# A change to a kernel

A Trainium2 kernel in raw Bass. Each change is traced through the code before it is run; then its result is given, and at the end why.

## The inputs

The reference program's inputs, by name, type and shape:

~~~text
x: float32 [4, 96, 64, 64]
L0_conv_ln_g: float32 [2, 96]
L0_conv_ln_b: float32 [2, 96]
L0_conv_in_w: float32 [2, 96, 384]
L0_conv_conv_w: float32 [2, 192, 4]
L0_conv_conv_b: float32 [2, 192]
L0_conv_xproj_w: float32 [2, 192, 38]
L0_conv_dt_w: float32 [2, 6, 192]
L0_conv_dt_b: float32 [2, 192]
L0_conv_A_log: float32 [2, 192, 16]
L0_conv_Dp: float32 [2, 192]
L0_conv_out_w: float32 [2, 192, 96]
L0_conv_gp_w: float32 [96, 96]
L0_conv_gp_b: float32 [96]
L0_conv_fus_w: float32 [96, 192]
L0_conv_fus_b: float32 [96]
L0_conv_bn_g: float32 [96]
L0_conv_bn_b: float32 [96]
L1_conv_in_w_a: float32 [192, 96]
L1_conv_conv_w_a: float32 [96, 1, 3, 3]
L1_conv_conv_b_a: float32 [96]
L1_conv_xproj_w_a: float32 [4, 22, 96]
L1_conv_dt_w_a: float32 [4, 96, 6]
L1_conv_dt_b_a: float32 [4, 96]
L1_conv_A_logs_a: float32 [384, 8]
L1_conv_Ds_a: float32 [384]
L1_conv_ln_g_a: float32 [96]
L1_conv_ln_b_a: float32 [96]
L1_conv_out_w_a: float32 [96, 96]
L1_conv_in_w_b: float32 [192, 96]
L1_conv_conv_w_b: float32 [96, 1, 3, 3]
L1_conv_conv_b_b: float32 [96]
L1_conv_xproj_w_b: float32 [4, 22, 96]
L1_conv_dt_w_b: float32 [4, 96, 6]
L1_conv_dt_b_b: float32 [4, 96]
L1_conv_A_logs_b: float32 [384, 8]
L1_conv_Ds_b: float32 [384]
L1_conv_ln_g_b: float32 [96]
L1_conv_ln_b_b: float32 [96]
L1_conv_out_w_b: float32 [96, 96]
L2_attn_w1: float32 [192, 96]
L2_attn_bn1_gamma: float32 [192]
L2_attn_bn1_beta: float32 [192]
L2_attn_bn1_mean: float32 [192]
L2_attn_bn1_var: float32 [192]
L2_attn_r: float32 [192, 192]
L2_attn_i: float32 [192, 192]
L2_attn_rb: float32 [192]
L2_attn_ib: float32 [192]
L2_attn_w2: float32 [96, 192]
L2_attn_bn2_gamma: float32 [96]
L2_attn_bn2_beta: float32 [96]
L2_attn_bn2_mean: float32 [96]
L2_attn_bn2_var: float32 [96]
L2_ffn_W1: float32 [384, 96]
L2_ffn_b1: float32 [384]
L2_ffn_W2: float32 [96, 384]
L2_ffn_b2: float32 [96]
L3_attn_Wqkv: float32 [96, 288]
L3_attn_bqkv: float32 [288]
L3_attn_Wff: float32 [96, 96]
L3_attn_bff: float32 [96]
L3_ffn_W1: float32 [384, 96]
L3_ffn_b1: float32 [384]
L3_ffn_W2: float32 [96, 384]
L3_ffn_b2: float32 [96]
~~~

## The kernel

This version passes the check below. Parts that the changes do not touch are left out, as marked.

~~~python
from contextlib import ExitStack
import numpy as np
import concourse.bass as bass
from concourse import mybir
F32 = mybir.dt.float32
BF16 = mybir.dt.bfloat16
F16 = mybir.dt.float16
F8 = mybir.dt.float8e5
ALU = mybir.AluOpType
ACT = mybir.ActivationFunctionType
C = 96
B = 4
HW = 64
L = HW * HW
T = 512
UNITS = B * L // T
EXP_LN = "natural_log_exp_and_others"
def wait(eng, semaphore, value):
    if isinstance(value, int) and value <= 0:
        return
    eng.wait_ge(semaphore, value)
class Phase:
    def __init__(self, nc, ctx, name):
        self.nc, self.ctx, self.name = nc, ctx, name
    def sb(self, name, shape, dt=F32):
        return self.ctx.enter_context(self.nc.sbuf_tensor(f"{self.name}_{name}", shape, dt))
    def ps(self, name, shape=(128, T), dt=F32):
        return self.ctx.enter_context(self.nc.psum_tensor(f"{self.name}_{name}", list(shape), dt))
    def sem(self, name):
        return self.nc.alloc_semaphore(f"{self.name}_{name}")
def mamba_phase(nc, name, x_layers, bc_rows, delta_rows, weights):
# ... lines 32 to 46 left out
    with nc.cleanup_on_exit(), ExitStack() as ctx:
# ... lines 48 to 90 left out
        s_w, s_w1, s_wconv1 = p.sem("w"), p.sem("w1"), p.sem("wconv1")
# ... lines 92 to 99 left out
        s_ln, s_rstd, s_xh, s_h, s_tail = p.sem("ln"), p.sem("rstd"), p.sem("xh"), p.sem("h"), p.sem("tail")
        s_before = p.sem("before")
# ... lines 102 to 133 left out
        def _(sp):
            def load_weights(lay, done, shared):
                w = weights[lay]
                for dst, src in ((w_in[lay], "in_w"), (w_conv[lay], "taps"), (conv_b[lay], "conv_b"), (dt_b[lay], "dt_b"),
                                 (skip[lay], "skip"), (ln_g[lay], "ln_g"), (ln_b[lay], "ln_b"), (x_dt[lay], "x_dt"),
                                 (w_dt[lay], "w_dt"), (w_out[lay], "w_out"), (a_neg[lay], "a_log")) + shared:
                    sp.dma_start(dst[:], w[src]).then_inc(done, 16)
# ... lines 141 to 199 left out
        def _(pe):
            pe.wait_ge(s_w, 16 * NW)
# ... lines 202 to 318 left out
        def _(act):
            act.wait_ge(s_w, 16 * NW)
            nc.scalar.preload_act_table_set(EXP_LN)
            def layer_weights(lay):
# ... lines 323 to 328 left out
                for half in range(2):
                    act.wait_ge(s_wd_ps, 2 * lay + half + 1)
                    nc.scalar.activation(w_proj[lay][:, half, 0:2 * C], y[:, 0:2 * C], ACT.Copy).then_inc(s_wd, 1)
# ... lines 332 to 334 left out
            def rsqrt(m):
                act.wait_ge(s_var, m + 1)
                wait(act, s_xh, m)
# ... lines 338 to 340 left out
            def affine(lay, m):
# ... lines 342 to 345 left out
                act.wait_ge(s_xh, m + 1)
# ... lines 347 to 350 left out
            def to_raw(lay, m, j):
# ... lines 352 to 356 left out
                else:
                    nc.scalar.activation(raw[:, j], pre[3 - j][0:C], ACT.Copy).then_inc(s_raw, 1)
# ... lines 359 to 375 left out
            def copy_bc(m):
# ... lines 377 to 379 left out
                nc.scalar.activation(bc[:], pre[0][C:C + 2 * N], ACT.Copy).then_inc(s_bc, 1)
            def square(m):
                act.wait_ge(s_mean, m + 1)
                wait(act, s_var, m)
                wait(act, s_xh, m)
                nc.scalar.activation(xm[:], pre[0][0:C], ACT.Copy).then_inc(s_xm, 1)
                nc.scalar.activation(sq[:], pre[0][0:C], ACT.Square).then_inc(s_sq, 1)
            def evict_y(n, half):
                act.wait_ge(s_red, 2 * QUADS * n + QUADS * (half + 1))
                wait(act, s_out, n)
                nc.scalar.activation(ysk[:, half], y[:], ACT.Copy).then_inc(s_ysk, 1)
            def evict_out(n):
                act.wait_ge(s_out, n + 1)
                wait(act, s_store, 16 * n)
                nc.scalar.activation(xo[:], out_ps[:], ACT.Copy).then_inc(s_xo, 1)
# ... lines 395 to 457 left out
        def _(dve):
# ... lines 459 to 463 left out
            dve.wait_ge(s_w, 16 * NW)
# ... lines 465 to 472 left out
            def times_b(n, v, g):
# ... lines 474 to 479 left out
                nc.vector.tensor_tensor(dbx_bank(g)[:], u_rep[b % 2][:], BC_rep[:, v, i], ALU.mult).then_inc(s_dbx, 1)
# ... lines 481 to 504 left out
        def _(pool):
            pool.wait_ge(s_set, 3)
            def normalise(m):
# ... lines 508 to 510 left out
                pool.tensor_tensor(xh[:], xm[:], rstd[:], ALU.mult).then_inc(s_xh, 1)
            def add_softplus(m, v, half):
                pool.wait_ge(s_sp, 2 * m + half + 1)
                wait(pool, s_delta_out[half], 16 * m)
                pool.tensor_tensor(delta[:, half], sp_relu[:, half], sp_ln[:, half], ALU.add).then_inc(s_delta[half], 1)
            def input_times_delta(m, v):
# ... lines 517 to 519 left out
                pool.tensor_tensor(du[:, v], delta[:], xc[:, v], ALU.mult).then_inc(s_du, 1)
            def gate(n, u, half):
                pool.wait_ge(s_ysk, 2 * n + half + 1)
                pool.tensor_tensor(ysk[:, half], ysk[:, half], sz[:, u, half], ALU.mult).then_inc(s_yg, 1)
            def body(n, u, lays):
                prev, _, nxt, ahead, _ = lays
                has_next, has_ahead = nxt is not None, ahead is not None
                for s in range(G):
# ... lines 528 to 532 left out
                    pool.tensor_tensor(prod[:, (G * u + s) % RING_P], hs[:, s % RING_H], BC_rep[:, u, QUADS + s % QUADS],
                                       ALU.mult).then_inc(s_prod, 1)
# ... lines 535 to 559 left out
def fusion_phase(nc, name, x_orig, mamba, x_res, x_norm, w):
    CH = L // T
    P2 = HW + 2
    with nc.cleanup_on_exit(), ExitStack() as ctx:
# ... lines 564 to 595 left out
        s_w, s_x0, s_m, s_eps = p.sem("w"), [p.sem(f"x0{b}") for b in range(B)], [p.sem(f"m{b}") for b in range(B)], p.sem("eps")
# ... lines 597 to 601 left out
        s_aff, s_res, s_gst, s_chain, s_g_ps, s_gln, s_grs, s_gsh = (
            p.sem("aff"), p.sem("res"), p.sem("gst"), p.sem("chain"), p.sem("g_ps"), p.sem("gln"),
            p.sem("grs"), p.sem("gsh"))
        s_norm, s_frame, s_out, s_zero = p.sem("norm"), [p.sem(f"frame{k}") for k in range(2)], p.sem("out"), p.sem("zero")
        block = ctx.enter_context(nc.Block())
        @block.sync
        def _(sp):
            for dst, src in ((gp_w, "gp_w"), (fus_m, "fus_m"), (fus_g, "fus_g"), (cols, "cols"), (groups, "groups")):
                sp.dma_start(dst[:], w[src]).then_inc(s_w, 16)
# ... lines 611 to 615 left out
            for b in range(B):
                sp.wait_ge(s_res, b + 1)
# ... lines 618 to 625 left out
        def _(pe):
            pe.wait_ge(s_w, 80)
# ... lines 628 to 642 left out
        def _(act):
            nc.scalar.preload_act_table_set(EXP_LN)
            act.wait_ge(s_w, 80)
# ... lines 646 to 678 left out
        def _(dve):
# ... lines 680 to 690 left out
            dve.wait_ge(s_w, 80)
            nc.vector.tensor_tensor(scale[:], rs[:], cols[:, 2:3], ALU.mult).then_inc(s_scale, 1)
            dve.wait_ge(s_scale, 1)
            dve.wait_ge(s_bn, 1)
            nc.vector.tensor_tensor(tmp[:], bn[:, 0:1], scale[:], ALU.mult).then_inc(s_scale, 1)
            dve.wait_ge(s_scale, 2)
            nc.vector.tensor_tensor(shift[:], cols[:, 3:4], tmp[:], ALU.subtract).then_inc(s_shift, 1)
            for b in range(B):
                dve.wait_ge(s_aff, b + 1)
                nc.vector.tensor_tensor(ob[:, b], ob[:, b], x0[:, b], ALU.add).then_inc(s_res, 1)
                dve.wait_ge(s_res, b + 1)
# ... lines 702 to 706 left out
            nc.vector.tensor_tensor(gm2[:], gmv[:, :, 0], gmv[:, :, 0], ALU.mult).then_inc(s_chain, 1)
            dve.wait_ge(s_chain, 1)
            nc.vector.tensor_tensor(gsq[:], gm2[:], gmv[:, :, 1], ALU.add).then_inc(s_chain, 1)
# ... lines 710 to 712 left out
            nc.vector.tensor_tensor(gm2[:], gneg[:], gneg[:], ALU.mult).then_inc(s_scale, 1)
# ... lines 714 to 716 left out
            nc.vector.scalar_tensor_tensor(gsh[:], gneg[:], -1.0, grs[:], op0=ALU.mult, op1=ALU.mult).then_inc(s_gsh, 1)
def ss2d_phase(nc, name, frames_io, x_out, proj_rows, weights, residual):
# ... lines 719 to 725 left out
    CH = L // T
# ... lines 727 to 735 left out
    with nc.cleanup_on_exit(), ExitStack() as ctx:
# ... lines 737 to 773 left out
        s_w, s_set, s_wconv, s_wd_ps, s_wd, s_aexp, s_a = (
# ... lines 775 to 784 left out
        s_mean, s_xm, s_sq, s_var, s_ln, s_rstd, s_xh, s_yn = (
# ... lines 786 to 837 left out
        def _(sp):
            def load_weights(lay, done, shared):
                w = weights[lay]
                for dst, src in ((w_in[lay], "in_w"), (taps[lay], "taps"), (cols[lay], "cols"), (dt_b[lay], "dt_b"),
                                 (ds_k[lay], "ds"), (x_dt[lay], "x_dt"), (w_dt[lay], "w_dt"), (w_out[lay], "w_out"),
                                 (a_neg[lay], "a_log")) + shared:
                    sp.dma_start(dst[:], w[src]).then_inc(done, 16)
# ... lines 845 to 857 left out
            def load_out(at_res):
                sp.dma_start(xres, residual.rearrange("c b t -> c (b t)")[:, bass.ds(at_res, T)]).then_inc(s_xres, 16)
# ... lines 860 to 947 left out
        def _(pe):
            pe.wait_ge(s_w, 16 * NW)
# ... lines 950 to 1099 left out
        def _(act):
            act.wait_ge(s_w, 16 * NW)
            nc.scalar.preload_act_table_set(EXP_LN)
            def state_weights(lay):
# ... lines 1104 to 1106 left out
                for k in range(D):
                    act.wait_ge(s_wd_ps, D * lay + k + 1)
                    nc.scalar.activation(w_proj[lay][:, k, 0:C], y[:, 0:C], ACT.Copy).then_inc(s_wd, 1)
# ... lines 1110 to 1119 left out
            def copy_z(f):
                act.wait_ge(s_z, f + 1)
                wait(act, s_yg, f)
                nc.scalar.activation(zraw[:], pre[1][0:C], ACT.Copy).then_inc(s_zr, 1)
# ... lines 1124 to 1138 left out
            def copy_bc(j, k):
                act.wait_ge(s_dd, j + 1)
                wait(act, s_prod, G * (j - D + 1))
                nc.scalar.activation(dbc[C:C + 2 * N, k % 2], pre[0][C:C + 2 * N], ACT.Copy).then_inc(s_bc, 1)
            def square(f):
                act.wait_ge(s_mean, f + 1)
                wait(act, s_out, f)
                wait(act, s_xh, f)
                nc.scalar.activation(xm[:], pre[1][0:C], ACT.Copy).then_inc(s_xm, 1)
                nc.scalar.activation(sq[:], pre[1][0:C], ACT.Square).then_inc(s_sq, 1)
            def evict_out(f, lay):
                act.wait_ge(s_out, f + 1)
                wait(act, s_store, 16 * f)
                if lay == 0:
                    nc.scalar.activation(xo[:, :, 1:HW + 1], split(pre[1][0:C]), ACT.Copy).then_inc(s_xo, 1)
                else:
                    nc.scalar.activation(xres, pre[1][0:C], ACT.Copy).then_inc(s_xo, 1)
# ... lines 1156 to 1160 left out
            def affine(f, lay):
                act.wait_ge(s_xh, f + 1)
# ... lines 1163 to 1250 left out
            def last_rsqrt(e):
                act.wait_ge(s_ln, TAIL + e + 1)
                if e >= 3:
                    act.wait_ge(s_xh, TAIL + e - 2)
                nc.scalar.activation(rstds[:, e % 3], lnvs[:, e % 2], ACT.Exp, scale=-0.5).then_inc(s_rstd, 1)
            def last_affine(e):
                act.wait_ge(s_xh, TAIL + e + 1)
# ... lines 1258 to 1263 left out
        def _(dve):
# ... lines 1265 to 1269 left out
            dve.wait_ge(s_w, 16 * NW)
# ... lines 1271 to 1288 left out
            def accumulate(j, k, image, r, started):
# ... lines 1290 to 1293 left out
                nc.vector.tensor_tensor(Yv, Yv, split(y[:]), ALU.add).then_inc(s_acc, 1)
            def finish(f, bank, e):
# ... lines 1296 to 1298 left out
                nc.vector.tensor_tensor(xm[:], bank[0:C], residuals[e % 4], ALU.add).then_inc(s_xo, 1)
            def body(n, lay, conv, out, nxt_lay):
# ... lines 1301 to 1309 left out
                for k in range(D):
                    j = D * n + k
                    for s in range(G):
# ... lines 1313 to 1322 left out
                        nc.vector.tensor_tensor_scan(hs[:, (G * k + s) % RING_H][:, way], dA[:, (2 * k + s) % 4][:, way],
                                                     (dbx_even[(BLOCKS * k + s // 2) % 2], u_rep[s // 2])[s % 2][:, way], carry[:, bass.ds(at + G * k + s, 1)],
                                                     op0=ALU.mult, op1=ALU.add).then_inc(s_scan, 1)
# ... lines 1326 to 1335 left out
            def last_centre(e):
                dve.wait_ge(s_mean, TAIL + e + 1)
                if e >= 4:
                    dve.wait_ge(s_xh, TAIL + e - 3)
# ... lines 1340 to 1342 left out
            def last_normalise(e):
# ... lines 1344 to 1346 left out
                nc.vector.tensor_tensor(xhs[:, e % 4], xms[:, e % 4], rstds[:, e % 3], ALU.mult).then_inc(s_xh, 1)
# ... lines 1348 to 1350 left out
        def _(pool):
            pool.wait_ge(s_set, 3)
            pool.wait_ge(s_wconv, 1)
            def add_softplus(j, slot):
# ... lines 1355 to 1357 left out
                pool.tensor_tensor(dbc[0:C, slot % 2], dbc[0:C, slot % 2], sp_ln[:], ALU.add).then_inc(s_delta, 1)
# ... lines 1359 to 1365 left out
            def normalise(f):
                pool.wait_ge(s_xm, f + 1)
                pool.wait_ge(s_rstd, f + 1)
                pool.tensor_tensor(xm[:], xm[:], sq[:], ALU.mult).then_inc(s_xh, 1)
            def gate(f):
                pool.wait_ge(s_yn, f + 1)
                pool.wait_ge(s_sz, f + 1)
                pool.tensor_tensor(xm[:], xm[:], zraw[:], ALU.mult).then_inc(s_yg, 1)
# ... lines 1374 to 1403 left out
            for e in range(CH):
# ... lines 1405 to 1408 left out
                pool.tensor_tensor(ygs[:, e % 4], yns[:, e % 4], szs[:, e], ALU.mult).then_inc(s_yg, 1)
RING = 4
# ... lines 1411 to 1424 left out
class TokenNorm:
    RING = 6
    def __init__(self, p, x, out, head, vars_=2):
        self.nc, self.x, self.out, self.HEAD, self.vars = p.nc, x, out, head, vars_
# ... lines 1429 to 1439 left out
        self.s_ln, self.s_rstd, self.s_xh = p.sem("ln"), p.sem("rstd"), p.sem("xh")
# ... lines 1441 to 1443 left out
    def later_loads(self, sp, source, first, end=B):
# ... lines 1445 to 1449 left out
    def average(self, pe, t):
        nc = self.nc
        if t < UNITS:
            if t == 0:
                pe.wait_ge(self.s_set, 2)
                pe.wait_ge(self.s_x[0], 16)
            elif t == 2:
                pe.wait_ge(self.s_x[1], 16)
            elif t % (L // T) == 0:
                pe.wait_ge(self.s_x[t // (L // T) + 1], 16)
            wait(pe, self.s_xm, t - 1)
            nc.tensor.matmul(self.mean[t % 2][0:C], self.mean_w[:], self.x[:, t * T:t * T + T],
                             start=True, stop=True).then_inc(self.s_mean, 1)
    def variance(self, pe, t):
        nc = self.nc
        n = t - 2
        if 0 <= n < UNITS:
            pe.wait_ge(self.s_sq, n + 1)
            wait(pe, self.s_ln, n - self.vars + 1)
            nc.tensor.matmul(self.var[n % self.vars][0:C], self.mean_w[:], self.sq[:, n % 3], start=True, stop=True
                             ).then_inc(self.s_var, 1)
# ... lines 1471 to 1473 left out
    def square(self, act, t):
# ... lines 1475 to 1477 left out
        if t < UNITS:
            act.wait_ge(self.s_xm, t + 1)
            wait(act, self.s_var, t - 2)
            nc.scalar.activation(self.sq[:, t % 3], self.xm[:, t % self.RING], ACT.Square).then_inc(self.s_sq, 1)
    def deviation(self, act, t):
        nc = self.nc
        n = t - 3
        if 0 <= n < UNITS:
# ... lines 1486 to 1490 left out
            wait(act, self.s_xh, n - 2)
            nc.scalar.activation(self.rstd[:, n % 3], self.lnv[:, n % 2], ACT.Exp, scale=-0.5
                                 ).then_inc(self.s_rstd, 1)
    def vector(self, dve, t):
# ... lines 1495 to 1499 left out
        if t < UNITS:
            dve.wait_ge(self.s_mean, t + 1)
            wait(dve, self.s_xh, t - self.RING + 1)
            wait(dve, self.s_sq, t - self.RING + 1)
            nc.vector.tensor_tensor(self.xm[:, t % self.RING], self.x[:, t * T:t * T + T], self.mean[t % 2][0:C], ALU.subtract
                                    ).then_inc(self.s_xm, 1)
        n = t - 4
        if 0 <= n < UNITS:
            dve.wait_ge(self.s_rstd, n + 1)
            nc.vector.tensor_tensor(self.out(n), self.xm[:, n % self.RING], self.rstd[:, n % 3], ALU.mult
                                    ).then_inc(self.s_xh, 1)
def ffn_phase(nc, name, x_in, x_out, w):
# ... lines 1512 to 1521 left out
    with nc.cleanup_on_exit(), ExitStack() as ctx:
# ... lines 1523 to 1546 left out
        mean_ps, var_ps = p.ps("mean_ps"), p.ps("var_ps")
        hid = [p.ps(f"hid{k}") for k in range(HB)]
        out = [p.ps(f"out{k}") for k in range(2)]
        s_w, s_wq, s_bq, s_set = p.sem("w"), p.sem("wq"), p.sem("bq"), p.sem("set")
# ... lines 1551 to 1553 left out
        s_hid, s_sum, s_act = p.sem("hid"), p.sem("sum"), p.sem("act")
        s_h8, s_out, s_o16, s_y16, s_res, s_store = (
# ... lines 1556 to 1558 left out
        def _(sp):
            sp.dma_start(x[:, 0:L], x_in(0)).then_inc(s_x[0], 16)
            for dst, src in ((w1, "w1"), (w2, "w2"), (b1, "b1"), (b2, "b2")):
                sp.dma_start(dst[:], w[src]).then_inc(s_w, 16)
            for b in range(1, B):
                sp.dma_start(x[:, b * L:b * L + L], x_in(b)).then_inc(s_x[b], 16)
            for b in range(B):
                sp.wait_ge(s_res, (b + 1) * PER)
# ... lines 1567 to 1569 left out
        def _(pe):
# ... lines 1571 to 1580 left out
            def hidden(n):
                pe.wait_ge(s_x8, n + 1)
                for j in range(J):
                    k = J * n + j
                    wait(pe, s_sum, k - HB + 1)
                    nc.tensor.matmul(hid[k % HB][:], w1q[:, 128 * j:128 * j + 128], x8[:, n % 2],
                                     start=True, stop=True).then_inc(s_hid, 1)
            def output(n):
                pe.wait_ge(s_h8, n + 1)
                wait(pe, s_o16, n - 1)
                for j in range(J):
                    last = nc.tensor.matmul(out[n % 2][0:C], w2q[:, j], h8[:, n % 2, j],
                                            start=(j == 0), stop=(j == J - 1))
                last.then_inc(s_out, 1)
            pe.wait_ge(s_set, 2)
            pe.wait_ge(s_wq, 2)
            staggered(((0, mean), (3, var), (7, hidden), (10, output)))
        @block.scalar
        def _(act):
# ... lines 1600 to 1607 left out
            def relu(n):
                wait(act, s_h8, n - 1)
                for j in range(J):
                    act.wait_ge(s_sum, J * n + j + 1)
                    nc.scalar.activation(act16[:, n % 2, j], sum16[:, n % 2, j], ACT.Relu, bias=b1f[:, j:j + 1]
                                         ).then_inc(s_act, 1)
            def round_out(n):
                act.wait_ge(s_out, n + 1)
                wait(act, s_y16, n - 1)
                nc.scalar.activation(out16[:, n % 2], out[n % 2][0:C], ACT.Copy).then_inc(s_o16, 1)
            def add_bias(n):
                act.wait_ge(s_o16, n + 1)
                wait(act, s_res, n - 1)
# ... lines 1621 to 1626 left out
        def _(dve):
# ... lines 1628 to 1633 left out
            def round_sums(n):
                for j in range(J):
# ... lines 1636 to 1638 left out
                    nc.vector.tensor_copy(sum16[:, n % 2, j], hid[k % HB][:]).then_inc(s_sum, 1)
# ... lines 1640 to 1645 left out
            dve.wait_ge(s_w, 64)
            nc.vector.tensor_copy(w1q[:], w1[:], saturate=False).then_inc(s_wq, 1)
            nc.vector.tensor_copy(w2q[:], w2[:], saturate=False).then_inc(s_wq, 1)
            nc.vector.tensor_copy(b1q[:], b1[:], saturate=False)
            nc.vector.tensor_copy(b2q[:], b2[:], saturate=False).then_inc(s_wq, 1)
            dve.wait_ge(s_wq, 3)
            nc.vector.tensor_copy(b1f[:], b1q[:]).then_inc(s_bq, 1)
            nc.vector.tensor_copy(b2f[:], b2q[:]).then_inc(s_bq, 1)
            staggered(((0, centre), (7, round_sums), (9, narrow)))
        @block.gpsimd
        def _(pool):
            def square(n):
                pool.wait_ge(s_xm, n + 1)
                wait(pool, s_var, n - 2)
                pool.tensor_tensor(sq[:, n % 3], xm[:, n % RING_X], xm[:, n % RING_X], ALU.mult).then_inc(s_sq, 1)
            def normalise(n):
                pool.wait_ge(s_rstd, n + 1)
                wait(pool, s_hid, J * (n - 1))
                pool.tensor_tensor(x8[:, n % 2], xm[:, n % RING_X], rstd[:, n % 2], ALU.mult, saturate=False
                                   ).then_inc(s_x8, 1)
            def add(n):
                pool.wait_ge(s_y16, n + 1)
                xs = x[:, n * T:n * T + T]
                pool.tensor_tensor(xs, xs, y16[:, n % 2], ALU.add).then_inc(s_res, 1)
# ... lines 1670 to 1697 stand in the diff
        @block.sync
# ... lines 1699 to 1708 stand in the diff
                sp.dma_start(x_out(b), x[:, b * L:b * L + L]).then_inc(s_store, 16)
            sp.wait_ge(s_store, 16 * B)
        @block.gpsimd
# ... lines 1712 to 1791 stand in the diff
def dft_constants():
    def root(turns):
        a = 2 * np.pi * (turns % L) / L
        return np.cos(a), np.sin(a)
    i = np.arange(HW)
    r, s = root(-HW * i[:, None] * i[None, :])
    f1 = np.stack([np.stack([r, s], -1), np.stack([-s, r], -1)]).reshape(2 * HW, 2 * HW) / HW
    n2, k1, k2 = i[:, None, None], i[None, :, None], i[None, None, :]
    r, s = root(-n2 * (k1 + HW * k2))
    mk = np.stack([np.stack([r, s], 2), np.stack([-s, r], 2)]).reshape(2 * HW, HW, 2 * HW)
    r, s = root(HW * i[:, None] * i[None, :])
    fa = np.stack([np.stack([r, s], -1), np.stack([-s, r], -1)]).reshape(2 * HW, 2 * HW)
    k1, n2, n1 = i[:, None, None], i[None, :, None], i[None, None, :]
    r, s = root(k1 * (n2 + HW * n1))
    gn = np.concatenate([r, -s]) / HW
    return {k: v.astype(np.float32) for k, v in (("f1", f1), ("mk", mk), ("fa", fa), ("gn", gn))}
class Transform:
    PAIRS = NC8 // 2
    COLS = NC8 * HID2
    OUTS = COLS // T
    def __init__(self, p, fixed, target):
# ... lines 1813 to 1815 left out
        self.first = [p.ps(f"first{k}") for k in range(2)]
        self.second = [p.ps(f"second{k}") for k in range(2)]
        self.s_first, self.s_mid = p.sem("first"), p.sem("mid")
        self.s_second, self.s_res = p.sem("second"), p.sem("res")
# ... lines 1820 to 1823 left out
    def tensor(self, pe, ready, products, between=lambda c: None):
# ... lines 1825 to 1831 left out
        def second(c):
            pe.wait_ge(self.s_mid, self.PAIRS * (c + 1))
            for k in range(self.OUTS):
                n = self.OUTS * c + k
                wait(pe, self.s_res, n - 1)
# ... lines 1837 to 1845 left out
    def scalar(self, act, between=lambda c: None):
        for n in range(self.OUTS * CHUNKS):
# ... lines 1848 to 1852 left out
            self.nc.scalar.activation(self.res[:, c % 2, k * T:k * T + T], self.second[n % 2][:], ACT.Copy
                                      ).then_inc(self.s_res, 1)
# ... lines 1855 to 1863 left out
    def store(self, sp, c):
        sp.wait_ge(self.s_res, self.OUTS * (c + 1))
# ... lines 1866 to 1870 left out
def fourier_in_phase(nc, name, x_in, scratch, w):
    with nc.cleanup_on_exit(), ExitStack() as ctx:
        p = Phase(nc, ctx, name)
        x = p.sb("x", [C, B * L])
        xn = p.sb("xn", [C + 1, B * L])
# ... lines 1876 to 1887 left out
        norm = TokenNorm(p, x, lambda n: xn[0:C, bass.ds(n * T, T)], 12)
        dft = Transform(p, f1, lambda c: scratch[c // NC8][:, c % NC8 * NC8:(c % NC8 + 1) * NC8])
        s_w, s_eps, s_ones = p.sem("w"), p.sem("epsset"), p.sem("ones")
# ... lines 1891 to 1894 left out
        def _(sp):
            loads = ((w1, "w1"), (gamma, "gamma"), (var, "var"), (beta, "beta"), (factor, "factor"),
                     (impulse, "impulse"), (f1, "f1"))
            norm.first_load(sp, x_in)
            norm.later_loads(sp, x_in, 1, 2)
            for dst, src in loads:
                sp.dma_start(dst[:], w[src]).then_inc(s_w, 16)
            norm.later_loads(sp, x_in, 2)
# ... lines 1903 to 1906 left out
        def _(pool):
            pool.memset(xn[C:C + 1], 1.0).then_inc(s_ones, 1)
        @block.tensor
        def _(pe):
            for t in range(norm.HEAD):
                norm.tensor(pe, t)
            pe.wait_ge(s_ones, 1)
            pe.wait_ge(s_w, 16 * 7)
            pe.wait_ge(s_w1a, 2)
            def products(c, j, bank):
                b, n2 = c // NC8, c % NC8 * NC8 + 2 * j
                for k in range(2):
                    tokens = xn[:, b * L + n2 + k:(b + 1) * L:HW]
# ... lines 1920 to 1922 left out
            def ready(c):
                if c % NC8 == 0:
                    pe.wait_ge(norm.s_xh, L // T * (c // NC8 + 1))
            dft.tensor(pe, ready, products, lambda c: norm.tensor(pe, norm.HEAD + c))
        @block.scalar
        def _(act):
            nc.scalar.preload_act_table_set(EXP_LN)
            for t in range(norm.HEAD - 2):
                norm.scalar(act, t)
            act.wait_ge(s_w, 16 * 7)
# ... lines 1933 to 1936 left out
            for t in range(norm.HEAD - 2, norm.HEAD):
                norm.scalar(act, t)
            dft.scalar(act, lambda c: norm.scalar(act, norm.HEAD + c))
        @block.vector
        def _(dve):
            nc.vector.memset(eps[:], 1e-5).then_inc(s_eps, 1)
            for t in range(norm.HEAD - 1):
                norm.vector(dve, t)
            dve.wait_ge(s_w, 16 * 7)
            dve.wait_ge(s_rs, 1)
            nc.vector.tensor_tensor(scale[:], gamma[:], rs[:], ALU.mult).then_inc(s_scale, 1)
            dve.wait_ge(s_scale, 1)
            nc.vector.tensor_tensor(w1a[:], w1[:], scale[:], ALU.mult).then_inc(s_w1a, 1)
            dve.wait_ge(s_w1a, 1)
            nc.vector.tensor_tensor(w1a[C:C + 1], beta[C:C + 1], w1a[C:C + 1], ALU.subtract).then_inc(s_w1a, 1)
            norm.vector(dve, norm.HEAD - 1)
            def middle(pair, place, bank):
                first_of_image = pair % (HW // 2) == 0
                nc.vector.scalar_tensor_tensor(place[0:HW], bank[0:HW], 0.0, factor[:, 0], op0=ALU.max, op1=ALU.mult
                                               ).then_inc(s_real, 1)
                nc.vector.scalar_tensor_tensor(place[HW:2 * HW], bank[0:HW], 0.0, factor[:, 1], op0=ALU.max,
                                               op1=ALU.mult).then_inc(s_bare if first_of_image else dft.s_mid, 1)
                if first_of_image:
                    dve.wait_ge(s_real, pair + 1)
                    dve.wait_ge(s_bare, pair // (HW // 2) + 1)
                    nc.vector.scalar_tensor_tensor(place[:, 0:HID2], impulse[:], float(HW), place[:, 0:HID2],
                                                   op0=ALU.mult, op1=ALU.add).then_inc(dft.s_mid, 1)
            dft.vector(dve, middle, lambda c: norm.vector(dve, norm.HEAD + c))
def fourier_mid_phase(nc, name, spectrum, scratch, w):
    RING = 3
    PAIRS = NC8 // 2
    with nc.cleanup_on_exit(), ExitStack() as ctx:
# ... lines 1969 to 1972 left out
        src = p.sb("src", [128, RING, NC8, HID2])
# ... lines 1974 to 1976 left out
        first = [p.ps(f"first{k}") for k in range(4)]
        z_ps = [p.ps(f"z{k}") for k in range(2)]
        second = [p.ps(f"second{k}") for k in range(2)]
        s_w = p.sem("w")
        s_in = [p.sem(f"in{k}") for k in range(RING)]
        s_first, s_mid, s_zps, s_z, s_second, s_res = (p.sem("first"), p.sem("mid"), p.sem("zps"), p.sem("z"),
# ... lines 1983 to 1986 left out
        def _(sp):
            def load(c):
                b, kc = divmod(c, NC8)
                wait(sp, s_first, PAIRS * (c - RING + 1))
                part = spectrum[b].rearrange("(k r) n h -> k (r n) h", r=2)
                sp.dma_start(src[:, c % RING], part[kc * NC8:(kc + 1) * NC8].rearrange("k p h -> p k h")
                             ).then_inc(s_in[c % RING], 16)
            sp.dma_start(mk[:, 0:NC8], w["mk"][:, 0:NC8]).then_inc(s_w, 16)
            load(0)
            sp.dma_start(fa[:], w["fa"]).then_inc(s_w, 16)
            sp.dma_start(w2[:], w["w2"]).then_inc(s_w, 16)
            sp.dma_start(mk[:, NC8:HW], w["mk"][:, NC8:HW]).then_inc(s_w, 16)
            load(1)
            load(2)
            for c in range(CHUNKS):
                if c + RING < CHUNKS:
                    load(c + RING)
                sp.wait_ge(s_res, 2 * c + 2)
# ... lines 2005 to 2009 left out
        def _(pe):
            def spectra(c, j):
                n = PAIRS * c + j
                if j == 0:
                    pe.wait_ge(s_in[c % RING], 16 * (c // RING + 1))
# ... lines 2015 to 2031 left out
            def transform(c, a):
                n = 2 * c + a
                pe.wait_ge(s_z, n + 1)
                wait(pe, s_res, n - 1)
                nc.tensor.matmul(second[a][:, 0:4 * C], fa[:], z[:, c % 2, a], start=True, stop=True
                                 ).then_inc(s_second, 1)
            pe.wait_ge(s_w, 64)
# ... lines 2039 to 2052 left out
        def _(act):
            def copy_z(c, a):
# ... lines 2055 to 2057 left out
                nc.scalar.activation(z[:, c % 2, a], z_ps[a][:, 0:4 * C], ACT.Copy).then_inc(s_z, 1)
            def copy_out(c, a):
# ... lines 2060 to 2063 left out
                nc.scalar.activation(res[:, c % 2, a], second[a][:, 0:4 * C], ACT.Copy).then_inc(s_res, 1)
# ... lines 2065 to 2077 left out
def fourier_out_phase(nc, name, x_in, x_out, spectrum, w):
    RING = 4
    with nc.cleanup_on_exit(), ExitStack() as ctx:
# ... lines 2081 to 2083 left out
        src = p.sb("src", [128, RING, NC8, C])
# ... lines 2085 to 2092 left out
        y_ps = [p.ps(f"y{v}") for v in range(4)]
        s_w, s_eps, s_ln, s_rs, s_scale, s_drop, s_shift = (
            p.sem("w"), p.sem("epsset"), p.sem("ln"), p.sem("rsset"), p.sem("scaleset"), p.sem("drop"),
            p.sem("shift"))
        s_in = [p.sem(f"in{k}") for k in range(RING)]
        s_x = [p.sem(f"x{b}") for b in range(B)]
        s_y_ps, s_o, s_res, s_out = p.sem("yps"), p.sem("oset"), p.sem("res"), p.sem("out")
        block = ctx.enter_context(nc.Block())
        @block.sync
        def _(sp):
            def load(c):
                b, q = divmod(c, NC8)
                wait(sp, s_y_ps, c - RING + 1)
                part = spectrum[b].rearrange("(n r) k h -> n (r k) h", r=2)
                sp.dma_start(src[:, c % RING], part[q * NC8:(q + 1) * NC8].rearrange("n p h -> p n h")
                             ).then_inc(s_in[c % RING], 16)
            sp.dma_start(cols[:], w["cols"]).then_inc(s_w, 16)
            sp.dma_start(gn[:], w["gn"]).then_inc(s_w, 16)
            for c in range(RING):
                load(c)
            sp.dma_start(x[:, 0], x_in(0)).then_inc(s_x[0], 16)
            for c in range(RING, CHUNKS):
# ... lines 2115 to 2118 left out
                if b and q == RING + 1:
                    sp.wait_ge(s_res, NC8 * b)
                    sp.dma_start(x_out(b - 1), x[:, b - 1]).then_inc(s_out, 16)
            sp.wait_ge(s_res, NC8 * B)
# ... lines 2123 to 2125 left out
        def _(pe):
            pe.wait_ge(s_w, 32)
            for c in range(CHUNKS):
                pe.wait_ge(s_in[c % RING], 16 * (c // RING + 1))
                wait(pe, s_o, c - 3)
                for i in range(NC8):
                    last = nc.tensor.matmul(y_ps[c % 4][0:C, i * HW:(i + 1) * HW], src[:, c % RING, i],
# ... lines 2133 to 2135 left out
        def _(act):
            nc.scalar.preload_act_table_set(EXP_LN)
            act.wait_ge(s_w, 32)
# ... lines 2139 to 2143 left out
            for c in range(CHUNKS):
                act.wait_ge(s_y_ps, c + 1)
                wait(act, s_res, c - 3)
                nc.scalar.activation(o[:, c % 4], y_ps[c % 4][0:C], ACT.Identity, bias=shift[:], scale=scale[:]
                                     ).then_inc(s_o, 1)
        @block.vector
        def _(dve):
            nc.vector.memset(eps[:], 1e-5).then_inc(s_eps, 1)
            dve.wait_ge(s_rs, 1)
            dve.wait_ge(s_w, 32)
            nc.vector.tensor_tensor(scale[:], rs[:], cols[:, 0:1], ALU.mult).then_inc(s_scale, 1)
            dve.wait_ge(s_scale, 1)
            nc.vector.tensor_tensor(drop[:], cols[:, 2:3], scale[:], ALU.mult).then_inc(s_drop, 1)
            dve.wait_ge(s_drop, 1)
            nc.vector.tensor_tensor(shift[:], cols[:, 1:2], drop[:], ALU.subtract).then_inc(s_shift, 1)
            for c in range(CHUNKS):
                dve.wait_ge(s_o, c + 1)
# ... lines 2161 to 2163 left out
                xs = x[:, b].rearrange("c (m n) -> c n m", n=HW)[:, q * NC8:(q + 1) * NC8]
                nc.vector.tensor_tensor(xs, xs, o[:, c % 4].rearrange("c (n m) -> c n m", m=HW), ALU.add
                                        ).then_inc(s_res, 1)
# ... lines 2167 to 2187 left out
def _blocks():
    sel = np.zeros((C, C // 32, 128), np.float32)
    gather = np.zeros((128, 32), np.float32)
# ... lines 2191 to 2195 left out
def _layout(inputs):
# ... lines 2197 to 2199 left out
    for i in range(2):
# ... lines 2201 to 2203 left out
        phases[f"mamba{i}"] = {
            "in_w": q["in_w"], "taps": np.broadcast_to(q["conv_w"].T[None], (C, 4, 2 * C)),
# ... lines 2206 to 2210 left out
            "sel": sel, "gather": gather, "ident": np.eye(C, dtype=np.float32)}
    q = {k[len("L0_conv_"):]: v for k, v in inputs.items() if k.startswith("L0_conv_")}
    phases["fusion"] = {
        "gp_w": q["gp_w"].T, "fus_m": q["fus_w"][:, :C].T, "fus_g": q["fus_w"][:, C:].T,
        "cols": np.stack([q["gp_b"], q["fus_b"], q["bn_g"], q["bn_b"]], 1),
        "groups": np.kron(np.eye(C // 3), np.ones((3, 3))).astype(np.float32) / np.float32(3)}
    for s in "ab":
# ... lines 2218 to 2220 left out
        phases[f"scan_{s}"] = {
            "in_w": q["in_w"].T, "taps": np.broadcast_to(q["conv_w"].reshape(C, 9).T[None], (C, 9, C)),
            "cols": np.stack([q["conv_b"], q["ln_g"], q["ln_b"]], 1),
            "dt_b": q["dt_b"].T, "ds": q["Ds"].reshape(4, C).T,
            "bc": xp[:, 6:22].transpose(2, 0, 1),
            "x_dt": xp[:, :6].transpose(1, 0, 2), "w_dt": q["dt_w"].transpose(2, 0, 1), "w_out": q["out_w"].T,
            "a_log": q["A_logs"].reshape(4, 3, 32, 2, 4).transpose(4, 2, 0, 1, 3).reshape(128, 24), "sel": sel, "gather": gather,
            "ident": np.eye(C, dtype=np.float32)}
    q = {k[len("L2_attn_"):]: v for k, v in inputs.items() if k.startswith("L2_attn_")}
    diagonals = np.stack([np.diagonal(q["r"])] * 2 + [np.diagonal(q["i"])] * 2)
    impulse = np.zeros((128, 2 * C), np.float32)
    impulse[0], impulse[HW] = q["rb"], q["ib"]
    phases["fourier"] = {
        "w1": np.concatenate([q["w1"].T, q["bn1_mean"][None]]),
        **{k: np.broadcast_to(q[f"bn1_{k}"][None], (C + 1, 2 * C)) for k in ("gamma", "var", "beta")},
        "factor": np.broadcast_to(diagonals.reshape(1, 2, 4 * C), (HW, 2, 4 * C)), "impulse": impulse,
        **dft_constants(),
        "w2": q["w2"].T.reshape(2, C, C).transpose(1, 0, 2),
        "cols": np.stack([q[f"bn2_{k}"] for k in ("gamma", "beta", "mean", "var")], 1)}
    for i in (2, 3):
        q = {k[len("L2_ffn_"):]: v for k, v in inputs.items() if k.startswith(f"L{i}_ffn_")}
        phases[f"ffn{i}"] = {
            "w1": q["W1"].T, "w2": q["W2"].T.reshape(3, 128, C).transpose(1, 0, 2),
            "b1": q["b1"].reshape(3, 128).T, "b2": q["b2"][:, None]}
    q = {k[len("L3_attn_"):]: v for k, v in inputs.items() if k.startswith("L3_attn_")}
    w, b = q["Wqkv"], q["bqkv"][None]
# ... lines 2247 to 2252 stand in the diff
def kernel(**inputs):
    import concourse.bacc as _bacc
    from concourse import mybir as _mybir
    from concourse.bass_utils import run_bass_kernel_spmd as _run
    units, images, phases = _layout({k: np.asarray(v) for k, v in inputs.items()})
    nc = _bacc.Bacc("TRN2", target_bir_lowering=False, num_devices=1)
    arrays = {}
    def dram(name, a):
        arrays[name] = np.ascontiguousarray(a)
        return nc.dram_tensor(name, arrays[name].shape, _mybir.dt.from_np(arrays[name].dtype),
                              kind="ExternalInput").ap()
    x_units, x_images = dram("x_units", units), dram("x_images", images)
    weights = {phase: {k: dram(f"in_{phase}_{k}", a) for k, a in w.items()} for phase, w in phases.items()}
    out = nc.dram_tensor("out", (B, C, L), _mybir.dt.float32, kind="ExternalOutput").ap()
    conv_attn_hybrid(nc, x_units, x_images, out, weights)
    r = _run(nc, [arrays], core_ids=[0])
    return r.results[0]["out"].reshape(B, C, HW, HW)
~~~

## The check

Each version is built for the chip and then run in the instruction-level simulator with its race detector on. The run must end, and the outputs must be finite and agree with the reference within bounds. A version can fail by a data race, a semaphore race, a deadlock, NaN or inf, wrong values, a read of memory that it has not written, or a refusal by the build. The simulator fills memory that was never written with NaN and refuses most reads of bytes that still belong to an earlier tile.

## Change 1, to the kernel above

~~~diff
--- before.py
+++ after.py
@@ -1670,28 +1670,33 @@
             staggered(((1, square), (6, normalise), (13, add)))
 def attention_phase(nc, name, x_in, x_out, w):
     TILES = L // 128
+    E = C + 1
     with nc.cleanup_on_exit(), ExitStack() as ctx:
         p = Phase(nc, ctx, name)
         x = p.sb("x", [C, B * L])
-        xn = p.sb("xn", [C + 1, B * L])
-        w_kv = p.sb("w_kv", [C + 1, 2 * C])
-        w_q = p.sb("w_q", [C, C + 1])
+        xn = p.sb("xn", [E, B * L])
+        w_kv = p.sb("w_kv", [E, 2 * C])
+        w_q = p.sb("w_q", [C, E])
         w_ff = p.sb("w_ff", [C, C])
-        b_ff = p.sb("b_ff", [C + 1, C])
+        b_ff = p.sb("b_ff", [E, C])
         heads = p.sb("heads", [C, C])
-        kv = p.sb("kv", [128, RING, 2 * C])
+        eye = p.sb("eye", [E, E])
+        turned = p.sb("turned", [128, RING, E])
+        gram = p.sb("gram", [E, E])
+        gk = p.sb("gk", [E, C])
         vk = p.sb("vk", [C, C])
         m1 = p.sb("m1", [C, C])
-        m2 = p.sb("m2", [C + 1, C])
+        m2 = p.sb("m2", [E, C])
         norm = TokenNorm(p, x, lambda n: xn[0:C, n * T:n * T + T], 6, 1)
-        kv_ps = [p.ps(f"kv_ps{k}") for k in range(2)]
-        sum_ps = p.ps("sum_ps")
+        turn_ps = [p.ps(f"turn_ps{k}") for k in range(2)]
+        gram_ps = p.ps("gram_ps")
         o_ps = [p.ps(f"o_ps{k}") for k in range(2)]
-        m_ps = o_ps[0]
+        small_ps = o_ps[0]
         s_w, s_ones, s_zero, s_bff = p.sem("w"), p.sem("ones"), p.sem("zero"), p.sem("bff")
-        s_kv_ps, s_kv, s_sum = p.sem("kv_ps"), p.sem("kv"), p.sem("sum")
-        s_vk, s_m1_ps, s_m1, s_m2_ps, s_m2 = (p.sem("vk"), p.sem("m1_ps"), p.sem("m1"), p.sem("m2_ps"),
-                                              p.sem("m2"))
+        s_turn_ps, s_turn, s_gram_ps = p.sem("turn_ps"), p.sem("turn"), p.sem("gram_ps")
+        s_gram, s_gk_ps, s_gk, s_vk_ps, s_vk, s_m1_ps, s_m1, s_m2_ps, s_m2 = (
+            p.sem("gram"), p.sem("gk_ps"), p.sem("gk"), p.sem("vk_ps"), p.sem("vk"), p.sem("m1_ps"), p.sem("m1"),
+            p.sem("m2_ps"), p.sem("m2"))
         s_o, s_res, s_store = p.sem("o"), p.sem("res"), p.sem("store")
         CH = L // T
         block = ctx.enter_context(nc.Block())
@@ -1699,10 +1704,10 @@
         def _(sp):
             norm.first_load(sp, x_in)
             norm.later_loads(sp, x_in, 1, 2)
-            for dst, src in ((w_kv, "w_kv"), (w_q, "w_q"), (w_ff, "w_ff"), (heads, "heads")):
+            for dst, src in ((eye, "eye"), (w_kv, "w_kv"), (w_q, "w_q"), (w_ff, "w_ff"), (heads, "heads")):
                 sp.dma_start(dst[:], w[src]).then_inc(s_w, 16)
             sp.wait_ge(s_zero, 1)
-            sp.dma_start(b_ff[C:C + 1], w["b_ff"]).then_inc(s_bff, 16)
+            sp.dma_start(b_ff[C:E], w["b_ff"]).then_inc(s_bff, 16)
             norm.later_loads(sp, x_in, 2)
             for b in range(B):
                 sp.wait_ge(s_res, (b + 1) * CH)
@@ -1712,80 +1717,122 @@
         def _(pool):
             pool.memset(b_ff[:], 0.0).then_inc(s_zero, 1)
             pool.wait_ge(s_zero, 1)
-            pool.memset(xn[C:C + 1], 1.0).then_inc(s_ones, 1)
+            pool.memset(xn[C:E], 1.0).then_inc(s_ones, 1)
         @block.tensor
         def _(pe):
             for t in range(norm.HEAD):
                 norm.tensor(pe, t)
-            pe.wait_ge(s_w, 64)
+            pe.wait_ge(s_w, 80)
             pe.wait_ge(s_ones, 1)
+            def turn(n):
+                if n % 4 == 0:
+                    pe.wait_ge(norm.s_xh, n // 4 + 1)
+                wait(pe, s_turn, n - 1)
+                nc.tensor.matmul(turn_ps[n % 2][:, 0:E], xn[:, n * 128:n * 128 + 128], eye[:], start=True, stop=True
+                                 ).then_inc(s_turn_ps, 1)
+            def keys(b):
+                wait(pe, s_res, CH * b)
+                pe.wait_ge(s_gram, b + 1)
+                nc.tensor.matmul(small_ps[0:E, 0:C], gram[:], w_kv[:, 0:C], start=True, stop=True).then_inc(s_gk_ps, 1)
+            def values_keys(b):
+                pe.wait_ge(s_gk, b + 1)
+                nc.tensor.matmul(small_ps[0:C, 0:C], w_kv[:, C:2 * C], gk[:], start=True, stop=True).then_inc(s_vk_ps, 1)
+            def feed(b):
+                pe.wait_ge(s_vk, b + 1)
+                nc.tensor.matmul(small_ps[0:C, 0:C], vk[:], w_ff[:], start=True, stop=True).then_inc(s_m1_ps, 1)
+            def queries(b):
+                pe.wait_ge(s_m1, b + 1)
+                nc.tensor.matmul(small_ps[0:E, 0:C], w_q[:], m1[:], start=True, stop=True).then_inc(s_m2_ps, 1)
+            def output(n):
+                pe.wait_ge(s_m2, n // CH + 1)
+                wait(pe, s_res, n - 1)
+                nc.tensor.matmul(o_ps[n % 2][0:C], m2[:], xn[:, n * T:n * T + T], start=True, stop=True
+                                 ).then_inc(s_o, 1)
+            late = {2: keys, 4: values_keys, 6: feed, 8: queries}
             for b in range(B):
-                def keys_values(t):
+                turn(TILES * b)
+                for t in range(TILES):
                     n = TILES * b + t
                     if t % 4 == 0:
-                        pe.wait_ge(norm.s_xh, CH * b + t // 4 + 1)
-                    wait(pe, s_kv, n - 1)
-                    nc.tensor.matmul(kv_ps[t % 2][:, 0:2 * C], xn[:, b * L + t * 128:b * L + t * 128 + 128],
-                                     w_kv[:], start=True, stop=True).then_inc(s_kv_ps, 1)
-                wait(pe, s_vk, b)
-                keys_values(0)
-                for t in range(TILES):
-                    if t % 4 == 0:
-                        norm.average(pe, norm.HEAD + CH * b + t // 4)
+                        norm.average(pe, norm.HEAD + n // 4)
                     if t % 4 == 2:
-                        norm.variance(pe, norm.HEAD + CH * b + t // 4)
+                        norm.variance(pe, norm.HEAD + n // 4)
                     if t + 1 < TILES:
-                        keys_values(t + 1)
-                    pe.wait_ge(s_kv, TILES * b + t + 1)
-                    nc.tensor.matmul(sum_ps[0:C, 0:C], kv[:, t % RING, C:2 * C], kv[:, t % RING, 0:C],
-                                     start=(t == 0), stop=(t == TILES - 1)).then_inc(s_sum, 1)
-                pe.wait_ge(s_vk, b + 1)
-                wait(pe, s_res, CH * b)
-                nc.tensor.matmul(m_ps[0:C, 0:C], vk[:], w_ff[:], start=True, stop=True).then_inc(s_m1_ps, 1)
-                pe.wait_ge(s_m1, b + 1)
-                nc.tensor.matmul(m_ps[0:C + 1, 0:C], w_q[:], m1[:], start=True, stop=True).then_inc(s_m2_ps, 1)
-                pe.wait_ge(s_m2, b + 1)
-                for c in range(CH):
-                    n = CH * b + c
-                    wait(pe, s_res, n - 1)
-                    nc.tensor.matmul(o_ps[c % 2][0:C], m2[:], xn[:, n * T:n * T + T], start=True, stop=True
-                                     ).then_inc(s_o, 1)
+                        turn(n + 1)
+                    if b and t in late:
+                        late[t](b - 1)
+                    if b and t >= 10 and t % 3 == 1:
+                        output(CH * (b - 1) + (t - 10) // 3)
+                    if t == 0:
+                        wait(pe, s_gram, b)
+                    pe.wait_ge(s_turn, n + 1)
+                    nc.tensor.matmul(gram_ps[0:E, 0:E], turned[:, n % RING], turned[:, n % RING],
+                                     start=(t == 0), stop=(t == TILES - 1)).then_inc(s_gram_ps, 1)
+            for t in late:
+                late[t](B - 1)
+            for c in range(CH):
+                output(CH * (B - 1) + c)
         @block.scalar
         def _(act):
             nc.scalar.preload_act_table_set(EXP_LN)
             for t in range(norm.HEAD):
                 norm.scalar(act, t)
             norm.deviation(act, norm.HEAD)
-            def copy(n, v):
-                act.wait_ge(s_kv_ps, n + 1)
-                wait(act, s_sum, n - RING + 1)
-                nc.scalar.activation(kv[:, v], kv_ps[v % 2][:, 0:2 * C], ACT.Copy).then_inc(s_kv, 1)
             for n in range(B * TILES):
-                copy(n, n % RING)
+                act.wait_ge(s_turn_ps, n + 1)
+                wait(act, s_gram_ps, n - RING + 1)
+                nc.scalar.activation(turned[:, n % RING], turn_ps[n % 2][:, 0:E], ACT.Copy).then_inc(s_turn, 1)
                 if n % 4 == 1:
                     norm.square(act, norm.HEAD + n // 4)
                 if n % 4 == 3:
                     norm.deviation(act, norm.HEAD + n // 4 + 1)
         @block.vector
         def _(dve):
+            def gram_of(b):
+                dve.wait_ge(s_gram_ps, TILES * (b + 1))
+                nc.vector.tensor_copy(gram[:], gram_ps[0:E, 0:E]).then_inc(s_gram, 1)
+            def keys_of(b):
+                dve.wait_ge(s_gk_ps, b + 1)
+                nc.vector.tensor_copy(gk[:], small_ps[0:E, 0:C]).then_inc(s_gk, 1)
+            def masked(b):
+                dve.wait_ge(s_vk_ps, b + 1)
+                nc.vector.tensor_tensor(vk[:], small_ps[0:C, 0:C], heads[:], ALU.mult).then_inc(s_vk, 1)
+            def fed(b):
+                dve.wait_ge(s_m1_ps, b + 1)
+                nc.vector.tensor_copy(m1[:], small_ps[0:C, 0:C]).then_inc(s_m1, 1)
+            def biased(b):
+                dve.wait_ge(s_m2_ps, b + 1)
+                nc.vector.tensor_tensor(m2[:], small_ps[0:E, 0:C], b_ff[:], ALU.add).then_inc(s_m2, 1)
+            def residual(n):
+                dve.wait_ge(s_o, n + 1)
+                xs = x[:, n * T:n * T + T]
+                nc.vector.tensor_tensor(xs, xs, o_ps[n % 2][0:C], ALU.add).then_inc(s_res, 1)
             for t in range(norm.HEAD):
                 norm.vector(dve, t)
-            dve.wait_ge(s_w, 64)
+            dve.wait_ge(s_w, 80)
             dve.wait_ge(s_bff, 16)
             for b in range(B):
                 for c in range(CH):
                     norm.vector(dve, norm.HEAD + CH * b + c)
-                dve.wait_ge(s_sum, TILES * (b + 1))
-                nc.vector.tensor_tensor(vk[:], sum_ps[0:C, 0:C], heads[:], ALU.mult).then_inc(s_vk, 1)
-                dve.wait_ge(s_m1_ps, b + 1)
-                nc.vector.tensor_copy(m1[:], m_ps[0:C, 0:C]).then_inc(s_m1, 1)
-                dve.wait_ge(s_m2_ps, b + 1)
-                nc.vector.tensor_tensor(m2[:], m_ps[0:C + 1, 0:C], b_ff[:], ALU.add).then_inc(s_m2, 1)
-                for c in range(CH):
-                    n = CH * b + c
-                    dve.wait_ge(s_o, n + 1)
-                    xs = x[:, n * T:n * T + T]
-                    nc.vector.tensor_tensor(xs, xs, o_ps[c % 2][0:C], ALU.add).then_inc(s_res, 1)
+                    if b and c == 0:
+                        keys_of(b - 1)
+                    if b and c == 1:
+                        masked(b - 1)
+                        fed(b - 1)
+                    if b and c == 2:
+                        biased(b - 1)
+                    if b and c >= 3:
+                        residual(CH * (b - 1) + c - 3)
+                for c in range(CH - 3, CH):
+                    if b:
+                        residual(CH * (b - 1) + c)
+                gram_of(b)
+            keys_of(B - 1)
+            masked(B - 1)
+            fed(B - 1)
+            biased(B - 1)
+            for c in range(CH):
+                residual(CH * (B - 1) + c)
 HID2 = 2 * C
 NC8 = 8
 CHUNKS = B * HW // NC8
@@ -2247,6 +2294,7 @@
     phases["attn"] = {
         "w_kv": np.concatenate([w[:, C:], b[:, C:]]), "w_q": np.concatenate([w[:, :C], b[:, :C]]).T,
         "w_ff": q["Wff"], "b_ff": q["bff"][None],
+        "eye": np.eye(C + 1, dtype=np.float32),
         "heads": np.kron(np.eye(6), np.full((16, 16), 16 ** -0.5)).astype(np.float32)}
     x = inputs["x"].reshape(B, C, L)
     return x.reshape(B, C, L // T, T).transpose(1, 2, 0, 3).reshape(C, UNITS, T), x, phases
~~~

### Trace

1. Hunks in order.
   - Names and buffers: `E = C + 1` = 97. `kv` goes; `eye`, `turned` [128,4,97], `gram` and `gk` come. In PSUM, `kv_ps` x2 becomes `turn_ps` x2, `sum_ps` becomes `gram_ps`, and `small_ps = o_ps[0]` replaces `m_ps`. Semaphores are renamed or added.
   - SP: a fifth weight DMA, `eye`. Pool: only the spelling of slices.
   - PE: `turn`, `keys`, `values_keys`, `feed`, `queries` and `output`. Work on image b-1 is woven into image b through `late` and `t >= 10`.
   - ACT: copies `turn_ps` to `turned`.
   - DVE: `gram_of` through `residual`, woven by c.
   - Layout: the array `eye` [97,97].

2. Space. Banks are mean 2, var 1 (`vars_`=1, as the count passed implies), turn 2, gram 1 and o 2, the same 8 as before. In SBUF, `kv` drops 3072 bytes per partition; `turned` takes 1552, `eye` 388, `gram` 388 and `gk` 384, together 2712. The total shrinks.

3. Weights. Five increments of 16 give 80, and both `pe.wait_ge(s_w, 80)` and `dve.wait_ge(s_w, 80)` ask for all of them. The DMAs stand before the `s_zero` wait, so nothing holds them. Layout writes `eye` under that name.

4. Algebra. `turn` gives xn_tile.T @ I, which is [128,97]. The gram matmul gives turned.T @ turned = G [97,97] over 32 tiles, `start` at t=0. `keys`: G.T @ Wk = G Wk, as G is symmetric, [97,96]. `values_keys`: Wv.T G Wk, [96,96] = V.T K. The old code had lhsT = kv columns C:2C and rhs = 0:C, also V.T K. Biases sit in row 96 of `w_kv` against the ones row of xn. `heads`, `w_ff`, `w_q` and `b_ff` apply as before. All is fp32, so only rounding changes.

5. Operand rules. Every output is at most 128x512 fp32 in one bank. DVE operations take one PSUM input each (`small_ps` with `heads` or `b_ff`). ACT reads PSUM and writes SBUF. For M=97 the Trainium skill (PSUM) says the bits of partitions 97..127 are set too; each group opens with start and nobody reads those partitions, so this is harmless.

6. Rings. `turn(n)` waits `s_turn >= n-1`, so copy n-2 has left bank n%2. The ACT copy n waits `s_turn_ps >= n+1` and `s_gram_ps >= n-3`, so gram matmul n-4 has read slot n%4. First trips: n=0 and 1 need no reuse wait. At n=32, turn waits s_turn 31 and the copy waits s_gram_ps 29. At n=127 the copy waits s_gram_ps 124. Consistent.

7. Can gram_ps be overwritten while DVE copies it? At t=0 PE does `wait(pe, s_gram, b)` before the start matmul, and DVE copies after `TILES * (b + 1)`. The bank is exclusive to each side in turn.

8. small_ps is o_ps[0]. Could `keys` overwrite an output not yet added? `keys(b)` waits `s_res >= 8b`: keys(1) waits 8, so residual(7) is complete. `values_keys` waits s_gk, `feed` s_vk and `queries` s_m1; each is incremented by the DVE read of the previous contents. `output(8b)` waits s_m2, the read of the queries result. output(8b+1) on o_ps[1] waits s_res 8b. Closed for every image.

9. SBUF scratch reused between images. gram_of(1) follows keys_of(0), which waited for keys(0) to finish reading `gram`. gk: masked(0) waited s_vk_ps. vk: fed(0) waited s_m1_ps. m1: biased(0) waited s_m2_ps. m2: biased(1) follows residual(7), which waited s_o 8, so all readers of the old m2 are done. xn is never recycled. x: residual(n) comes after DVE waited for mean n and centred it; the store waits s_res (b+1)*8.

10. Output indices: t>=10 with t%3==1 gives 10,13,...,31, so (t-10)//3 = 0..7, all eight. DVE: c=3..7 gives residual 0..4, then 5,6,7. Complete, in order.

11. Deadlock at image 1. vector(14) needs mean 15, PE n=32, whose average needs s_xm 13: fine. The gram at n=32 needs s_gram 1; gram_of(0) needs only gram 31 and vector(13), whose mean is at n=28. keys_of(0) needs keys at t=2, which needs s_gram 1. vector(15) needs the average at t=4, which needs s_xm 14. values_keys at t=4 needs s_gk, met before vector(15). feed at t=6 needs masked, after vector(15). vector(16) needs the average at t=8; queries there needs s_m1, incremented before vector(16). output(0) at t=10 needs biased(0), after vector(16). No cycle.

12. Could outputs block a mean that DVE needs? output(2) at t=16 waits s_res 1, residual(0) behind vector(17), mean at t=12. output(3) at t=19 waits residual(1) behind vector(18), mean at t=16. output(6) at t=28 waits s_res 5: residual(4) behind vector(21), whose average stands earlier in that same t=28 trip. output(7) at t=31 waits residual(5), which needs output(5) only. This is the tightest place, and it holds.

13. ACT stalls: `square(HEAD+m)` at local t=4j+1 needs the vector of c=j. For j=1, t=5, keys_of came at t=2; for j=2, t=9, fed came at t=6; for j=3, t=13, biased came at t=8; for j=4, t=17, residual(0) needs output at t=10; for j=7, t=29, residual(3) needs t=19. At the next image's t=1, vector sits behind residuals 5..7 and gram_of, with outputs through t=31 and gram 31 issued earlier. PE can pass each of those, since copies up to 4j+1 precede the square. Variance at t=4j+2 waits squares two groups back and `s_ln` from deviation at the previous group's end.

14. turn on a unit boundary: turn at t=4j of an image needs unit 8b+j normalised, vector c=j-2, always earlier. At n=123, turn(124) needs s_xh 32, vector(35), c=5 of b=3, behind residual(17), output at t=13. Fine.

15. Tail. After the loop keys(3) waits s_res 24 and s_gram 4; DVE did residual(23), gram_of(3), then keys_of(3), and the two sequences match step by step. output(24..31) wait s_res n-1 against residual(24..31). The last store waits 32.

16. Semaphores: each new one has a single incrementing engine and thresholds that count its increments, so no wait can be met by a different source. Lines 1429 to 1439, 1486 to 1490 and 1495 to 1499 are left out, but their calls keep their order.

17. Weighing: no fault found. The riskiest access is keys(b) writing o_ps[0] while residuals of the previous image might be reading it, closed by `wait(pe, s_res, CH * b)`; the riskiest wait is output(6) at t=28, closed by the average placed before it. The forecast is that this version passes.

Verdict before the run: it passes the check (chance of passing: 91 in 100).

### Result

The version passed the check. It also gave the right result on a Trainium2 chip.

## Why change 1 passed

A near version deadlocked:

~~~text
DeadlockException: Deadlock detected!
simulate(): machine quiescent with 12 timeline(s) still parked — deadlock:
  Core 0: DVE waits for PE, PE waits for ACT, ACT waits for DVE.
  The program has branches, so an instruction said to be still to come may never run.
  Core 0: DVE is stuck at I-32218 (TensorTensor, kernel.py:1797): attn_vk_ps (Sem123) is 0 and must be >= 1. PE I-30873 (Matmult, kernel.py:1739) would add 1, but comes 6 instructions after I-30862, where PE is stuck; 3 more instructions would add to it.
[cut]
~~~

From that version to this one:

~~~diff
--- before.py
+++ after.py
@@ -1789,13 +1789,17 @@
         @block.vector
         def _(dve):
-            def weights_of(b):
+            def gram_of(b):
                 dve.wait_ge(s_gram_ps, TILES * (b + 1))
                 nc.vector.tensor_copy(gram[:], gram_ps[0:E, 0:E]).then_inc(s_gram, 1)
+            def keys_of(b):
                 dve.wait_ge(s_gk_ps, b + 1)
                 nc.vector.tensor_copy(gk[:], small_ps[0:E, 0:C]).then_inc(s_gk, 1)
+            def masked(b):
                 dve.wait_ge(s_vk_ps, b + 1)
                 nc.vector.tensor_tensor(vk[:], small_ps[0:C, 0:C], heads[:], ALU.mult).then_inc(s_vk, 1)
+            def fed(b):
                 dve.wait_ge(s_m1_ps, b + 1)
                 nc.vector.tensor_copy(m1[:], small_ps[0:C, 0:C]).then_inc(s_m1, 1)
+            def biased(b):
                 dve.wait_ge(s_m2_ps, b + 1)
                 nc.vector.tensor_tensor(m2[:], small_ps[0:E, 0:C], b_ff[:], ALU.add).then_inc(s_m2, 1)
@@ -1811,4 +1815,11 @@
                 for c in range(CH):
                     norm.vector(dve, norm.HEAD + CH * b + c)
+                    if b and c == 0:
+                        keys_of(b - 1)
+                    if b and c == 1:
+                        masked(b - 1)
+                        fed(b - 1)
+                    if b and c == 2:
+                        biased(b - 1)
                     if b and c >= 3:
                         residual(CH * (b - 1) + c - 3)
@@ -1816,5 +1827,9 @@
                     if b:
                         residual(CH * (b - 1) + c)
-                weights_of(b)
+                gram_of(b)
+            keys_of(B - 1)
+            masked(B - 1)
+            fed(B - 1)
+            biased(B - 1)
             for c in range(CH):
                 residual(CH * (B - 1) + c)
~~~

The easiest place to break was the handshake between DVE's small-matrix copies and PE's `late` matmuls, which sit inside the next image's trips.

PE issues `values_keys(b - 1)` at t=4. To get there it needs ACT's copies. At n=33 ACT runs `norm.square(act, norm.HEAD + n // 4)`, that is square(14), which waits for `s_xm` 15. That increment comes from `norm.vector` number 14, the c=0 call of image 1.

In the near version DVE had to finish the whole of `weights_of(0)` before that call. Its message puts DVE at a TensorTensor with `attn_vk_ps` 0 and needing 1. PE is parked before the Matmult that would add it, waiting for ACT, and ACT waits for DVE. Likely PE stood at the gram matmul of n=34, which needs copy 34, and ACT at square(14). The printed part of the message names neither wait.

Here only `gram_of(b)` stays at the image's end. It needs only matmuls of that image, and none of them waits for a later DVE call. `keys_of` follows c=0, `masked` and `fed` follow c=1, and `biased` follows c=2, so each wait comes after the centring that lets ACT and PE reach its producer. `feed` at t=6 needs copies up to n=37, which stand before square(15), so from ACT's squares it needs only square(14), fed by c=0.

The deciding rule comes from the code: each engine's block runs its waits in written order. The message confirms the cycle.

The trace in hindsight. Steps 11 to 13 decided it: they pair each woven DVE wait with the PE trip that feeds it and the `vector` call ACT needs first. Step 13's line on `s_ln` rests on left-out lines of `TokenNorm`; step 16's remark that the calls "keep their order" can be read from the diff. The trace did not follow DVE's `s_rstd` wait; for vector(14) it needs count 11, made by deviation(13) at n=27, early enough on the printed lines. The pass settles these doubts for the simulated program, and the correct chip result agrees. The trace treated output(6) at t=28 as the riskiest wait. The near run shows that the place that really broke was the c=0 and c=1 one, which step 11 also closed.

To carry over. When one engine's work on block b-1 is moved into another engine's loop over block b, check for each consumer wait that every call the producer's trip depends on, through third engines too, stands before that wait in the consumer's order.
